# A change to a kernel

A Trainium2 kernel in raw Bass. Each change is traced through the code before it is run; then its result is given, and at the end why.

## The inputs

From the reference program:

~~~python
kernel_name = 'mk_cond_resid_d4_seqx_r4_aca9e0'
~~~

The reference program's inputs, by name, type and shape:

~~~text
x: float32 [64, 64, 512]
itok_B_1_198: int32 [64]
itok_B_0_7: int32 [64]
fside_8xS_0: float32 [8, 64]
L0_cond_weights: float32 [200, 64, 64]
L1_cond_weights: float32 [8, 64, 64]
L2_cond_weights: float32 [8, 64, 64]
L3_cond_Wg: float32 [512, 2048]
L3_cond_Wu: float32 [512, 2048]
L3_cond_Wd: float32 [2048, 512]
L3_cond_Ag: float32 [8, 512, 16]
L3_cond_Bg: float32 [8, 16, 2048]
L3_cond_Au: float32 [8, 512, 16]
L3_cond_Bu: float32 [8, 16, 2048]
L3_cond_Ad: float32 [8, 2048, 16]
L3_cond_Bd: float32 [8, 16, 512]
~~~

## The kernel

This version passes the check below. Parts that the changes do not touch are left out, as marked.

~~~python
from contextlib import ExitStack
import concourse.bass as bass
from concourse import mybir
F32 = mybir.dt.float32
F32R = mybir.dt.float32r
I32 = mybir.dt.int32
U32 = mybir.dt.uint32
ALU = mybir.AluOpType
ACT = mybir.ActivationFunctionType
P = 128
SAMPLES, C, T = 64, 64, 512
ADAPTERS, RANK = 8, 16
HIDDEN = 2048
KC = T // P
BLOCKS = HIDDEN // P
PAIRS = SAMPLES // 2
HALVES = 2
HPAIRS = PAIRS // HALVES
TP = 4
TILES = HPAIRS // TP
TOK = TP * P
STEPS = BLOCKS * TILES
BODY = 2 * TILES
TURNS = STEPS // BODY
CHUNKS = ((0, 512), (512, 1024), (1024, 1536), (1536, 1664))
WCOLS = CHUNKS[-1][1]
GATE, UP, DOWN, ADOWN = (lo for lo, _ in CHUNKS)
NCH = len(CHUNKS)
ACH = 2
ADAPTERS_IN = -1
FIRST_BLOCK = ((), (), (0, 1), (2, 3))
CONV = ACH + NCH * BLOCKS
DB = TP + 1
BCH = 4
BCOLS = BLOCKS * 2 * P // BCH
def cond_resid_kernel(nc, x, subject, adapter, w0_rows, w1_rows, w2_rows, bias_t, w_all, a_all, b_rows, bd_rows, out):
    b_table = nc.dram_tensor("b_table", (2 * P * BLOCKS, 2 * P), F32).ap()
    e_table = nc.dram_tensor("e_table", (ADAPTERS * C, C), F32).ap()
    x3_next = nc.dram_tensor("x3_next", (HPAIRS, P, T), F32).ap()
    with ExitStack() as ctx:
# ... lines 41 to 46 left out
        xt_hi = sb("xt_hi", [P, KC, TILES * TOK], F32R)
        xt_lo = sb("xt_lo", [P, KC, TILES * TOK], F32R)
# ... lines 49 to 52 left out
        w_hi = sb("w_hi", [P, 2, WCOLS], F32R)
        w_lo = sb("w_lo", [P, 2, WCOLS], F32R)
# ... lines 55 to 66 left out
        eb_hi = sb("eb_hi", [P, TP, C], F32R)
        eb_lo = sb("eb_lo", [P, TP, C], F32R)
        eb_raw = sb("eb_raw", [P, TP, C])
        e_sum = sb("e_sum", [P, TP, C])
        ea_one = sb("ea_one", [P, 1, P])
        eb_one = sb("eb_one", [P, 1, C])
# ... lines 73 to 99 left out
        pd = [bank(f"pd{i}") for i in range(2)]
        pv = bank("pv")
        px = bank("px")
        layer_bank = [pd[0], pd[1], px, pv]
# ... lines 104 to 106 left out
        eb_four = [eb_raw[:, :, :], four(acc[:, 15, 0:TP * C]), four(acc[:, 15, TP * C:2 * TP * C]),
                   four(h_hi[:, 1, 0:TP * C].bitcast(F32)), eb_raw[:, :, :]]
# ... lines 109 to 111 left out
        b_parts = [[u[:, part, j * BCOLS:(j + 1) * BCOLS] for part in range(2)] for j in range(2)] \
            + [[xt[:, j, TOK:TOK + BCOLS] for xt in (xt_hi, xt_lo)] for j in range(2)]
# ... lines 114 to 116 left out
        b_in = [sem(f"b_in{i}") for i in range(BCH)]
        bdn_in = sem("bdn_in")
        raw_in = [sem(f"raw_in{c}") for c in range(NCH)]
        b_out = [sem(f"b_out{i}") for i in range(BCH)]
# ... lines 121 to 142 left out
        e_add = sem("e_add")
# ... lines 144 to 153 left out
        xt_done = sem("xt_done")
        a_mm = sem("a_mm")
        ua_hi = sem("ua_hi")
        ua_done = sem("ua_done")
        sel_done = sem("sel_done")
        sel_mm = sem("sel_mm")
        u_done = sem("u_done")
        v_zero = sem("v_zero")
# ... lines 162 to 169 left out
        down_mm = sem("down_mm")
        down_add = sem("down_add")
# ... lines 172 to 179 left out
        def conv(half, blk, c):
            if isinstance(blk, int) and blk == ADAPTERS_IN:
                return CONV * half + NCH + c + 1
            if isinstance(blk, int) and blk == 0:
                return CONV * half + c + 1
            return blk * NCH + (CONV * half + ACH + c + 1)
        def raw_loads(half, blk, c):
            if c >= ACH:
                return blk + (BLOCKS * half + 1)
            if isinstance(blk, int) and blk <= 0:
                return (BLOCKS + 1) * half + (2 if blk == ADAPTERS_IN else 1)
            return blk + ((BLOCKS + 1) * half + 2)
# ... lines 192 to 194 left out
        def adds(n): return n + 1
        def comb(q):
            return q + (TILES + 1 - HPAIRS)
        def layer_in(j, first_half):
            if first_half:
                tail = slice((TILES - 1) * TOK, TILES * TOK)
                return xt_hi[:, j, tail], xt_lo[:, j, tail]
            return xn_hi[:, :], xn_lo[:, :]
        def lows(q):
            if isinstance(q, int) and q < HPAIRS:
                return q // 2 + 1
            return q + (HPAIRS // 2 - HPAIRS + 1)
        ua_parts = [(xn_hi[:, :], xn_lo[:, :]), (ya_hi[:, :], ya_lo[:, :])]
# ... lines 208 to 217 stand in the diff
            def load_raw(half, blk, c):
                lo, hi = CHUNKS[c]
                if not isinstance(blk, int):
                    src = w_all[bass.ds(blk, 1), :, lo:hi].rearrange("a p n -> (a p) n")
                elif blk == ADAPTERS_IN:
                    src = a_all[:, lo:hi]
                else:
                    src = w_all[blk, :, lo:hi]
# ... lines 226 to 231 left out
            def store_b(j):
                sp.wait_ge(b_lo_done, j + 1)
                table = b_table.rearrange("(g p k) n -> g p (k n)", g=2, k=BLOCKS)
                for part in range(2):
                    sp.dma_start(table[part, :, j * BCOLS:(j + 1) * BCOLS],
                                 b_parts[j][part].bitcast(F32)).then_inc(b_out[j], 16)
            def load_xn(q, slot):
                src = (x[2 * q:2 * q + 2] if isinstance(q, int) else x[bass.ds(q * 2, 2)])
# ... lines 240 to 244 left out
            for s in range(2):
                sp.dma_start(bias_src[s * C:(s + 1) * C, :], bias_t).then_inc(ints_in, 16)
# ... lines 247 to 252 left out
            sp.wait_ge(e_add, 1)
            sp.dma_start(e_table.rearrange("(j p) n -> p j n", p=P), e_sum[:, :, :]).then_inc(e_out, 16)
            load_b(2)
            load_b(3)
            for c in range(ACH):
                sp.wait_ge(w_done, conv(0, 0, c))
                load_raw(0, ADAPTERS_IN, c)
# ... lines 260 to 263 left out
            for j in range(1, BCH):
# ... lines 265 to 274 left out
            def store_y(half, t):
                first = 2 * TP * (half * TILES + t)
                sp.wait_ge(y_add, half * HPAIRS + TP * (t + 1))
                sp.dma_start(out[first:first + 2 * TP].rearrange("(q s) c t -> (s c) q t", s=2),
# ... lines 279 to 283 left out
            def after_conversion(half, i, k, last):
                blk = i * 2 + k // TILES
                if isinstance(i, int) and i == 0 and k < TILES:
                    chunks = FIRST_BLOCK[k]
                else:
                    chunks = (k % TILES,)
                for c in chunks:
                    if not last:
                        sp.wait_ge(w_done, conv(half, blk + 1, c))
                        load_raw(half, blk + 2, c)
                    elif half + 1 < HALVES:
                        if k < TILES:
                            sp.wait_ge(w_done, conv(half, blk + 1, c))
                            load_raw(half + 1, 0, c)
                        else:
                            sp.wait_ge(w_done, conv(half + 1, 0, c))
                            load_raw(half + 1, ADAPTERS_IN if c < ACH else 1, c)
            def body(half, i, last):
                for k in range(BODY):
                    blk = i * 2 + (k // TILES)
# ... lines 304 to 314 left out
                    if half == 0 and k % TILES == TILES - 1:
                        slot = k // TILES
                        q = blk + HPAIRS
                        sp.wait_ge(layer_add, q + 1)
                        if isinstance(blk, int):
                            dst = x3_next[blk]
                        else:
                            dst = x3_next[bass.ds(blk, 1)].rearrange("a p t -> (a p) t")
# ... lines 323 to 326 left out
            for half in range(HALVES):
                for c in range(ACH):
                    sp.wait_ge(w_done, conv(half, ADAPTERS_IN, c))
# ... lines 330 to 342 left out
            for j in range(BCH):
                sp.wait_ge(b_out[j], 2 * 16)
            sp.wait_ge(e_out, 16)
        @block.gpsimd
        def _(gp):
            chain = [0]
            def link(ins):
                chain[0] += 1
                ins.then_inc(pool_step, 1)
                gp.wait_ge(pool_step, chain[0])
            gp.iota(p_int[:, 0:1], [[0, 1]], base=0, channel_multiplier=1).then_inc(consts, 1)
            gp.iota(r_int[:, :], [[1, RANK]], base=P, channel_multiplier=-1).then_inc(consts, 1)
            link(gp.memset(ident[:, :], 0.0))
            gp.affine_select(out=ident[:, :], in_=ident[:, :], compare_op=ALU.not_equal, fill=1.0, base=0,
                             pattern=[[-1, P]], channel_multiplier=1).then_inc(consts, 1)
            def wait_before_gather(semaphore, value):
                gp.wait_ge(semaphore, value)
                gp.sem_inc(may_gather, 1)
            def gather_rows(dst, table, rows, semaphore):
                gp.indirect_dma_start(out=dst, out_offset=None, in_=table,
                                      in_offset=bass.IndirectOffsetOnAxis(ap=rows.bitcast(U32), axis=0)
                                      ).then_inc(semaphore, 16)
            def gather_tile(e):
                gp.wait_ge(idx_done, 1)
                gp.wait_ge(e_sum_done, 1)
                for j in range(TP):
                    q = (e - 1) * TP + j
                    gather_rows(ea_four[e][:, j, :], w0_rows, idx_w[:, q, 0:1], e_tile_in[e - 1])
                gp.wait_ge(e_out, 16)
                for j in range(TP):
                    q = (e - 1) * TP + j
                    gather_rows(eb_four[e][:, j, :], e_table, idx_w[:, q, 1:2], e_tile_in[e - 1])
            def gather_b(half, m, parity, slot):
                for j in range(TP):
                    q = half * HPAIRS + (m % TILES) * TP + j
                    gp.indirect_dma_start(
# ... lines 379 to 381 left out
            def comb_in(e):
                gp.wait_ge(e_hi_done, e + 1)
                gp.tensor_tensor(et_lo[:, 0:1, :], em_one[:, :, :], et_hi[:, 0:1, :], ALU.subtract)
                gp.tensor_tensor(eb_lo[:, 0:1, :], eb_one[:, :, :], eb_hi[:, 0:1, :], ALU.subtract
                                 ).then_inc(e_lo_done, 1)
                gp.wait_ge(e_masked, e - 1)
                gp.tensor_tensor(e_sum[:, 0:1, :], ea_one[:, :, 0:C], eb_one[:, :, :], ALU.add
                                 ).then_inc(e_sum_done, 1)
            def comb_out(e):
                gp.wait_ge(bd_hi_done, e)
                gp.tensor_tensor(bd_lo[:, 0:1, :], em_one[:, :, :], bd_hi[:, 0:1, :], ALU.subtract
                                 ).then_inc(bd_done, 1)
            def split_x(q, j, source, first_half):
                hi, lo = layer_in(j, first_half)
                gp.wait_ge(lx_hi, q + 1)
                gp.tensor_tensor(lo, source, hi, ALU.subtract).then_inc(lx_lo_p, 1)
            def next_block(parity, count):
                gp.tensor_scalar(idx_b[:, parity, :], idx_b[:, 1 - parity, :], 1.0, None, ALU.add
                                 ).then_inc(idx_next, 1)
                wait_before_gather(idx_next, count)
            def split_odd(t):
                for j in (1, 3):
                    split_x(t * TP + j, j, acc[:, t * TP + j, :], True)
            def step_lo(slot, n):
                gp.wait_ge(h_hi_done, n + 1)
                gp.tensor_tensor(h_lo[:, slot, :], h[:, :], h_hi[:, slot, :], ALU.subtract
                                 ).then_inc(h_lo_done, 1)
            def half_start(half):
                gp.tensor_copy(idx_b[:, 0, :], idx_b0[:, :]).then_inc(idx_next, 1)
                gp.wait_ge(idx_next, BLOCKS * half + 1)
# ... lines 412 to 427 stand in the diff
                        split_odd(t + 2)
                    step_lo(t % 2, half * STEPS + t)
                    gp.wait_ge(up_mm, half * STEPS + t + 1)
                    m = t + 2
                    if m == TILES:
# ... lines 433 to 436 left out
            def clear_v(t):
                gp.wait_ge(v_done, t + 1)
                gp.memset(vacc[:, t * TOK:(t + 1) * TOK], 0.0).then_inc(v_zero, 1)
            def pair_work(i, k):
# ... lines 441 to 443 left out
                if c == 0:
                    src = (idx_w[:, q, :] if isinstance(q, int)
                           else idx_w[:, bass.ds(q, 1), :].rearrange("p a b -> p (a b)"))
                    gp.tensor_copy(idx_now[:, :], src).then_inc(pool_step, 1)
                    if not (isinstance(q, int) and q == HPAIRS):
                        gp.wait_ge(e_sum_done, e)
# ... lines 450 to 452 left out
                elif c == 1:
                    comb_in(e)
                elif c == 2:
                    split_x(q, 0, xn[:, slot, :], False)
                    comb_out(e)
            def body(half, i, last, start=0):
                for k in range(start, BODY):
                    n = i * BODY + (half * STEPS + k)
# ... lines 461 to 464 left out
                        if m % TILES == 0:
                            next_block((m // TILES) % 2, i * 2 + (BLOCKS * half + m // TILES + 1))
                        wait_before_gather(up_mm, n + 2)
                        gather_b(half, m, (m // TILES) % 2, m % 2)
                    if half == 0:
# ... lines 470 to 478 stand in the diff
                body(half, 0, False, start=EARLY - 1)
                with gp.Fori(1, TURNS - 1) as i:
                    body(half, i, False)
                body(half, TURNS - 1, True)
        @block.scalar
        def _(act):
            def copy(dst, src):
                return act.activation(dst, src, ACT.Copy)
            def comb_in(e, n):
                act.wait_ge(e_t_done, e + 1)
                if not (isinstance(e, int) and e == 0):
# ... lines 490 to 492 left out
            def comb_out(e, n, layers):
                act.wait_ge(e_masked, e)
                if not (isinstance(layers, int) and layers == 0):
# ... lines 496 to 498 left out
            def split_x(q, j, source, first_half):
                hi, _ = layer_in(j, first_half)
                copy(hi, source).then_inc(lx_hi, 1)
            def w_high(half, blk, c, slot):
                lo, hi = CHUNKS[c]
                act.wait_ge(raw_in[c], raw_loads(half, blk, c) * 16)
                copy(w_hi[:, slot, lo:hi], w_raw[:, lo:hi]).then_inc(w_hi_done, 1)
            def transpose(half, t):
                g = half * TILES + t
                if g == 1:
                    for j in range(2, BCH):
                        act.wait_ge(b_out[j], 2 * 16)
                for c, psum in enumerate(tile_banks(t)[0]):
                    act.wait_ge(tr_mm, g * KC + c + 1)
                    copy(xt_hi[:, c, t * TOK:(t + 1) * TOK], psum[:, :]).then_inc(xt_hi_done, 1)
            def products(half, t):
                g = half * TILES + t
                for m, psum in enumerate(tile_banks(t)[1]):
                    act.wait_ge(a_mm, g * 2 + m + 1)
# ... lines 518 to 521 left out
                    copy(ua_parts[m][0], psum[:, :]).then_inc(ua_hi, 1)
            def opening(events):
                for what, m in events:
                    if what == "comb_in":
                        comb_in(m, TP)
                    elif what == "comb_out" and m:
                        comb_out(m, TP, (m - 1) * TP)
# ... lines 529 to 537 left out
                    elif what == "w":
                        for c in range(ACH if m == ADAPTERS_IN else NCH):
                            w_high(0, m, c, 1 if m == ADAPTERS_IN else 0)
                    elif what == "transpose":
                        transpose(0, m)
                    elif what == "products":
                        products(0, m)
            def step_silu(n, slot):
                act.wait_ge(gate_mm, n + 1)
                act.wait_ge(h_done, hs(n))
                act.activation(silu[:, :], pg[slot][:, :], ACT.Silu).then_inc(silu_done, 1)
            def step_hi(n, slot, first=False):
                act.wait_ge(h_done, hs(n + 1))
                if not first:
                    act.wait_ge(down_mm, downs((n - 1) * DB))
                copy(h_hi[:, slot, :], h[:, :]).then_inc(h_hi_done, 1)
            def v_high(half, t):
                cols = slice(t * TOK, (t + 1) * TOK)
                act.wait_ge(v_masked, half * TILES + t + 1)
                act.wait_ge(up_mm, (half + 1) * STEPS - TILES + t + 1)
                copy(u[:, 0, cols], vacc[:, cols]).then_inc(v_hi_done, 1)
            def pair_work(i, k):
# ... lines 560 to 562 left out
                if c == 1:
                    comb_in(e, 1)
                elif c == 2:
                    if isinstance(q, int) and q == HPAIRS:
# ... lines 567 to 570 left out
                    comb_out(e, 1, q)
            def first_block(half, k):
                for c in FIRST_BLOCK[k]:
                    act.wait_ge(a_mm, 2 * TILES * (half + 1))
                    if half and c >= ACH:
                        act.wait_ge(down_mm, downs(half * STEPS * DB))
# ... lines 577 to 585 stand in the diff
                        comb_in(t + 3, TP)
                    products(half, t + 1)
                    if half == 0 and t + 3 <= TILES:
                        comb_out(t + 3, TP, (t + 2) * TP)
                    first_block(half, t)
                    if half == 0 and t < 2:
                        pair_work(0, t)
            def body(half, i, last, start=0):
                first = isinstance(i, int) and i == 0
                for k in range(start, BODY):
                    n = i * BODY + (half * STEPS + k)
                    c, slot = k % TILES, k // TILES
                    blk = i * 2 + slot
                    if last and k > TILES:
                        v_high(half, k - TILES - 1)
                    if not (last and k == BODY - 1):
                        step_silu(n + 1, (k + 1) % 2)
                        step_hi(n + 1, (k + 1) % 2)
                    if first and slot == 0:
                        if k >= EARLY:
                            first_block(half, k)
                    elif not (last and (slot == 1 and half + 1 == HALVES)):
                        act.wait_ge(down_mm, downs((n - c) * DB))
                        if last and slot == 1:
                            w_high(half + 1, 0, c, 0)
                        else:
                            w_high(half, blk + 1, c, 1 - slot)
                    if half == 0:
                        pair_work(i, k)
            opening(OPENING)
# ... lines 616 to 619 left out
            for half in range(HALVES):
                if half:
                    for c in range(ACH):
                        act.wait_ge(up_mm, half * STEPS)
                        w_high(half, ADAPTERS_IN, c, 1)
                    transpose(half, 0)
                    v_high(half - 1, TILES - 1)
                    products(half, 0)
# ... lines 628 to 634 left out
        def _(dve):
            chain = [0]
            def link(ins):
                chain[0] += 1
                ins.then_inc(dve_step, 1)
                dve.wait_ge(dve_step, chain[0])
            def masked(dst, src, n):
                return dve.tensor_tensor(
                    dst[:, 0:n, :].rearrange("p j (s d) -> p j s d", s=2),
                    src.unsqueeze(2).to_broadcast([P, n, 2, C]),
                    half_mask[:, :].unsqueeze(1).unsqueeze(3).to_broadcast([P, n, 2, C]), ALU.mult)
            def comb_in(e):
# ... lines 647 to 654 left out
                masked(em_four, ea_four[e][:, :, C:2 * C], TP).then_inc(e_t_done, 1)
# ... lines 656 to 661 left out
                dve.tensor_tensor(e_sum[:, :, :], ea_four[e][:, :, 0:C], eb_four[e], ALU.add
# ... lines 663 to 665 left out
                dve.tensor_tensor(eb_lo[:, :, :], eb_four[e], eb_hi[:, :, :], ALU.subtract
                                  ).then_inc(e_lo_done, 1)
            def comb_in_one(e):
                dve.wait_ge(e_in, (e - TILES) * 2 * 16)
                dve.wait_ge(bd_done, e - 1)
                masked(em_one, ea_one[:, :, C:2 * C], 1).then_inc(e_t_done, 1)
# ... lines 672 to 678 stand in the diff
                    masked(em_four if n == TP else em_one, e_sum[:, 0:n, :], n).then_inc(e_masked, 1)
                if isinstance(e, int) and 0 < e <= TILES:
                    dve.wait_ge(bd_hi_done, e)
                    dve.tensor_tensor(bd_lo[:, :, :], em_four, bd_hi[:, :, :], ALU.subtract
                                      ).then_inc(bd_done, 1)
            def w_low(half, blk, c, slot):
                lo, hi = CHUNKS[c]
                dve.wait_ge(w_hi_done, conv(half, blk, c))
                dve.tensor_tensor(w_lo[:, slot, lo:hi], w_raw[:, lo:hi], w_hi[:, slot, lo:hi],
                                  ALU.subtract).then_inc(w_done, 1)
            def add_layer(q, dst, psum, bias_col):
                dve.wait_ge(layer_mm, q + 1)
                dve.scalar_tensor_tensor(out=dst, in0=psum[:, :], scalar=bias_col, in1=dst,
                                         op0=ALU.add, op1=ALU.add).then_inc(layer_add, 1)
            def transpose(half, t):
                g = half * TILES + t
                cols = slice(t * TOK, (t + 1) * TOK)
                for c, psum in enumerate(tile_banks(t)[0]):
                    dve.wait_ge(xt_hi_done, g * KC + c + 1)
                    dve.tensor_tensor(xt_lo[:, c, cols], psum[:, :], xt_hi[:, c, cols], ALU.subtract
                                      ).then_inc(xt_done, 1)
            def products(half, t):
                g = half * TILES + t
                for m, psum in enumerate(tile_banks(t)[1]):
# ... lines 703 to 709 stand in the diff
                    first = 2 * (half * HPAIRS + t * TP + j)
                    if g * TP + j >= 2:
                        dve.wait_ge(sel_mm, g * TP + j - 1)
                    dve.tensor_tensor(
                        sel[:, j % 2],
                        pattern[:, :, :].unsqueeze(2).to_broadcast([P, 2, 2, 4 * RANK]),
                        onehot[:, first:first + 2].unsqueeze(1).unsqueeze(3).to_broadcast([P, 2, 2, 4 * RANK]),
# ... lines 717 to 723 stand in the diff
                if half:
                    dve.wait_ge(bdown_mm, (half - 1) * HPAIRS + TP * (t + 1))
                dve.wait_ge(sel_mm, (g + 1) * TP)
                for m, psum in enumerate(tile_banks(t)[2]):
                    dve.tensor_tensor(
                        u[:, m, t * TOK:(t + 1) * TOK].rearrange("p (j s c) -> p j s c", j=TP, s=2),
                        psum[:, :].rearrange("p (j s c) -> p j s c", j=TP, s=2),
                        half_mask[:, :].unsqueeze(1).unsqueeze(3).to_broadcast([P, TP, 2, C]),
                        ALU.mult).then_inc(u_done, 1)
            def opening(events):
                for what, m in events:
                    if what == "comb_in":
                        comb_in(m)
                    elif what == "comb_out":
                        comb_out(m, TP)
                    elif what == "b":
# ... lines 740 to 742 left out
                        if m == BCH - 1:
                            dve.wait_ge(b_lo_done, BCH)
                            dve.memset(vacc[:, :], 0.0).then_inc(v_zero, 1)
# ... lines 746 to 751 left out
                    elif what == "layer":
                        for j in range(TP):
                            q = m * TP + j
                            if q % 2:
                                dve.wait_ge(lx_lo_p, lows(q))
                            add_layer(q, acc[:, q, :], layer_bank[j], bias[:, q:q + 1])
                    elif what == "w":
                        for c in range(ACH if m == ADAPTERS_IN else NCH):
                            w_low(0, m, c, 1 if m == ADAPTERS_IN else 0)
# ... lines 761 to 768 stand in the diff
            link(dve.tensor_scalar(p_int[:, 5:6], p0, 6, None, ALU.logical_shift_right))
            link(dve.tensor_copy(half_mask[:, 1:2], p_int[:, 5:6]))
            link(dve.tensor_scalar(half_mask[:, 0:1], half_mask[:, 1:2], -1.0, 1.0, ALU.mult, ALU.add))
            def numbers():
                dve.tensor_scalar(p_int[:, 1:2], p0, 4, None, ALU.logical_shift_right)
                dve.tensor_scalar(p_int[:, 2:3], p0, 63, None, ALU.bitwise_and)
# ... lines 775 to 783 left out
                for s in range(2):
                    rows = slice(s * C, (s + 1) * C)
# ... lines 786 to 789 left out
                dve.tensor_scalar(idx_w[:, :, 0], pair_su[:, :], float(C), p_f[:, 1:2], ALU.mult, ALU.add)
                dve.tensor_scalar(idx_w[:, :, 1], pair_ad[:, :], float(C), p_f[:, 1:2], ALU.mult, ALU.add)
# ... lines 792 to 805 left out
            def step_h(n, slot, first=False):
                dve.wait_ge(up_mm, n + 1)
                dve.wait_ge(silu_done, silus(n + 1))
                if not first:
                    dve.wait_ge(h_lo_done, n)
                dve.tensor_tensor(h[:, :], silu[:, :], pu[slot][:, :], ALU.mult).then_inc(h_done, 1)
            def v_low(half, t):
                cols = slice(t * TOK, (t + 1) * TOK)
                dve.wait_ge(v_hi_done, half * TILES + t + 1)
                dve.tensor_tensor(u[:, 1, cols], vacc[:, cols], u[:, 0, cols], ALU.subtract).then_inc(v_done, 1)
            def v_mask(half, t):
                cols = slice(t * TOK, (t + 1) * TOK)
                first = 2 * (half * HPAIRS + t * TP)
                dve.wait_ge(down_add, adds(((half + 1) * STEPS - TILES + t + 1) * DB))
                v3 = vacc[:, cols].rearrange("p (s c) -> p s c", c=C)
                dve.tensor_tensor(
                    v3, v3, onehot[:, first:first + 2 * TP].unsqueeze(2).to_broadcast([P, 2 * TP, C]),
                    ALU.mult).then_inc(v_masked, 1)
            def finish(half, t):
                for j in range(TP):
# ... lines 826 to 833 stand in the diff
                    else:
                        j = b if b < 2 else b - 1
                        dst, psum = acc[:, t * TP + j, :], pd[j % 2]
                    dve.tensor_tensor(dst, psum[:, :], dst, ALU.add).then_inc(down_add, 1)
            def pair_work(i, k):
                c, slot = k % TILES, k // TILES
# ... lines 840 to 843 left out
                elif c == 2:
                    comb_out(e, 1)
                elif c == 3:
                    dve.wait_ge(lx_lo_p, lows(q))
                    add_layer(q, xn[:, slot, :], px,
                              bias[:, q:q + 1] if isinstance(q, int) else bias[:, bass.ds(q, 1)])
            def early_steps(half):
                for t in range(EARLY):
                    if half == 0:
# ... lines 853 to 869 stand in the diff
                        pair_work(0, t)
            def body(half, i, last, start=0):
                first = isinstance(i, int) and i == 0
                for k in range(start, BODY):
                    n = i * BODY + (half * STEPS + k)
                    c, slot = k % TILES, k // TILES
                    blk = i * 2 + slot
                    if last and k > TILES:
                        v_low(half, k - TILES - 1)
                    if not (last and k == BODY - 1):
                        step_h(n + 1, (k + 1) % 2)
                    if k >= start + (1 if start else 0):
                        add_down(n, c)
                    if last and slot == 1:
                        v_mask(half, c)
                    if first and slot == 0:
# ... lines 886 to 888 left out
                    elif not last or slot == 0:
                        w_low(half, blk + 1, c, 1 - slot)
# ... lines 891 to 896 left out
            opening(OPENING[:2])
            tables()
            opening(OPENING[2:])
            dve.wait_ge(bdn_hi_done, 1)
            dve.tensor_tensor(bdn_lo[:, :], silu[:, :], bdn_hi[:, :], ALU.subtract).then_inc(bdn_done, 1)
            dve.sem_inc(h_done, 1)
            dve.sem_inc(down_add, 1)
            for half in range(HALVES):
                if half:
                    for c in range(ACH):
# ... lines 907 to 914 stand in the diff
                with dve.Fori(1, TURNS - 1) as i:
                    body(half, i, False)
                body(half, TURNS - 1, True)
            v_low(HALVES - 1, TILES - 1)
            finish(HALVES - 1, TILES - 1)
        @block.tensor
        def _(pe):
            def split_product(psum, w_parts, x_parts, chunks=1, close=True, fresh=True):
                done = 0
                for c in range(chunks):
                    for wi, xi in ((0, 0), (0, 1), (1, 0)):
                        ins = pe.matmul(psum, w_parts[wi](c), x_parts[xi](c), start=(fresh and done == 0),
                                        stop=(close and done == 3 * chunks - 1))
                        done += 1
                return ins
# ... lines 930 to 936 stand in the diff
            def layer(q, j, psum, first_half):
                hi, lo = layer_in(j, first_half)
                pe.wait_ge(lx_lo_v if first_half and q % 2 == 0 else lx_lo_p, lows(q))
                split_product(psum[:, :], [lambda c: bd_hi[:, j, :], lambda c: bd_lo[:, j, :]],
                              [lambda c: hi, lambda c: lo]).then_inc(layer_mm, 1)
            def layers(t):
                pe.wait_ge(bd_done, t + 1)
                for j in range(TP):
                    layer(t * TP + j, j, layer_bank[j], True)
            def transpose(half, t):
# ... lines 947 to 951 left out
                for c, psum in enumerate(tile_banks(t)[0]):
                    for j in range(TP):
                        ins = pe.transpose(psum[:, j * P:(j + 1) * P],
                                           acc[:, t * TP + j, c * P:(c + 1) * P], ident[:, :])
                    ins.then_inc(tr_mm, 1)
# ... lines 957 to 974 stand in the diff
                            ins = pe.matmul(psum[:, j * P:(j + 1) * P],
                                            sel[:, j % 2, part].rearrange("p s e -> p (s e)"),
                                            ua_parts[m][part][:, j * P:(j + 1) * P],
                                            start=(part == 0), stop=(part == 1))
                    ins.then_inc(sel_mm, 1)
            def hidden(half, m, n, t, wslot, slot, blk, loads, selections=0):
                psum, base, done = ((pg[slot], GATE, gate_mm), (pu[slot], UP, up_mm))[m]
                cols = slice(t * TOK, (t + 1) * TOK)
                pe.wait_ge(w_done, conv(half, blk, m))
                if not (isinstance(n, int) and n % STEPS == 0):
                    pe.wait_ge(*((silu_done, silus(n - 1)), (h_done, hs(n - 1)))[m])
                split_product(psum[:, :],
                              [lambda c, w=w: w[:, wslot, base + c * P:base + (c + 1) * P] for w in (w_hi, w_lo)],
                              [lambda c, s=s: s[:, c, cols] for s in (xt_hi, xt_lo)],
                              chunks=KC, close=False)
                if m == 0:
                    pe.wait_ge(b_got_in[slot], loads)
                if selections:
                    pe.wait_ge(u_done, selections)
                for j in range(TP):
                    ins = pe.matmul(psum[:, j * P:(j + 1) * P], b_got[:, slot, j, m * P:(m + 1) * P],
# ... lines 996 to 1002 stand in the diff
                    if b == 0:
# ... lines 1004 to 1009 stand in the diff
                                            [lambda c, s=s: s[:, slot, :] for s in (h_hi, h_lo)])
                    else:
                        j = b if b < 2 else b - 1
                        ins = split_product(pd[j % 2][:, :],
# ... lines 1014 to 1019 stand in the diff
                    q = t * TP + j
                    if j >= 2:
                        pe.wait_ge(y_add, half * HPAIRS + q - 1)
                    split_product(pd[q % 2][:, :],
                                  [lambda c, m=m: u[:, m, q * P:(q + 1) * P] for m in range(2)],
                                  [lambda c, w=w: w[:, :] for w in (bdn_hi, bdn_lo)]
                                  ).then_inc(bdown_mm, 1)
            def opening(events):
                for what, m in events:
                    if what == "comb_out":
                        if m:
                            pe.wait_ge(e_add, m)
# ... lines 1032 to 1034 left out
                    elif what == "layer":
# ... lines 1036 to 1038 left out
                    elif what == "products":
                        products(0, m)
                    elif what == "select":
                        select(0, m)
            def early_steps(half):
                g0, n0 = half * TILES, half * STEPS
# ... lines 1045 to 1072 stand in the diff
                if c == 2:
                    pe.wait_ge(layer_add, q)
                    combine(comb(q), 1)
                elif c == 3:
                    pe.wait_ge(e_add, comb(q) + 1)
                    pe.wait_ge(bd_done, comb(q))
                    layer(q, 0, px, False)
            def body(half, i, last, start=0):
                for k in range(start, BODY):
                    n = i * BODY + (half * STEPS + k)
                    slot = k // TILES
                    m = k + 1
                    nxt = (half, n + 1, m % TILES, (m // TILES) % 2, m % 2, i * 2 + m // TILES,
                           i * (BODY * TP * 8) + ((half * STEPS + m) // 2 + 1) * TP * 16,
                           (half * TILES + TILES) * 2 if start and k == start else 0)
                    if not (last and k == BODY - 1):
                        hidden(nxt[0], 0, *nxt[1:])
                        hidden(nxt[0], 1, *nxt[1:])
                    if last and k > TILES + 1:
                        pe.wait_ge(y_add, half * HPAIRS + TP * (k - TILES - 1))
                    if not (start and k == start):
                        down(half, n, slot, k % 2, i * 2 + slot)
                    if last and k > TILES:
                        pe.wait_ge(down_add, adds((n + 1) * DB))
# ... lines 1097 to 1101 left out
            opening(OPENING)
            for half in range(HALVES):
                if half:
                    pe.wait_ge(silu_done, silus(half * STEPS))
                    pe.wait_ge(h_done, hs(half * STEPS))
                    transpose(half, 0)
                    products(half, 0)
                    pe.wait_ge(y_add, half * HPAIRS - TP)
                    finish(half - 1, TILES - 1)
                    select(half, 0)
# ... lines 1112 to 1120 left out
def kernel(x, itok_B_1_198, itok_B_0_7, fside_8xS_0, L0_cond_weights, L1_cond_weights, L2_cond_weights,
# ... lines 1122 to 1128 left out
    def by_block(w):
        return a(w).reshape(KC, P, BLOCKS, P).transpose(2, 1, 0, 3).reshape(BLOCKS, P, KC * P)
    def adapters_in(w):
        return a(w).reshape(ADAPTERS, KC, P, RANK).transpose(2, 1, 0, 3).reshape(P, KC * P)
    def adapters_out(w):
        return a(w).reshape(P, BLOCKS, 1, P)
    def with_transposed(w):
        return np.concatenate([a(w), a(w).transpose(0, 2, 1)], axis=2).reshape(-1, 2 * C)
    arrays = {
# ... lines 1138 to 1142 left out
        "w2_rows": a(L2_cond_weights).reshape(-1, C),
# ... lines 1144 to 1156 left out
    out = nc.dram_tensor("out", (SAMPLES, C, T), F32, kind="ExternalOutput").ap()
# ... lines 1158 to 1160 left out
    return r.results[0]["out"]
~~~

## The check

Each version is built for the chip and then run in the instruction-level simulator with its race detector on. The run must end, and the outputs must be finite and agree with the reference within bounds. A version can fail by a data race, a semaphore race, a deadlock, NaN or inf, wrong values, a read of memory that it has not written, or a refusal by the build. The simulator fills memory that was never written with NaN and refuses most reads of bytes that still belong to an earlier tile.

## Change 1, to the kernel above

~~~diff
--- before.py
+++ after.py
@@ -208,10 +208,12 @@
         def tile_banks(t):
             if t == 0:
                 return pg + pu, pg, pu
-            return [pd[0], pd[1], px, pv], pd, [px, pv]
-        OPENING = (("comb_in", 0), ("comb_out", 0), ("b", 0), ("b", 1), ("w", 0), ("x", 0), ("b", 2), ("b", 3),
-                   ("w", ADAPTERS_IN), ("comb_in", 1), ("comb_out", 1), ("layer", 0), ("x", 1),
-                   ("transpose", 0), ("products", 0), ("comb_in", 2), ("comb_out", 2), ("select", 0))
+            return [px, pv, pd[0], pd[1]], [px, pv], [px, pv]
+        def combination_bank(e):
+            return pd[0] if isinstance(e, int) and 2 < e <= TILES else px
+        OPENING = (("comb_in", 0), ("comb_out", 0), ("b", 0), ("b", 1), ("w", 0), ("x", 0), ("comb_in", 1),
+                   ("w", ADAPTERS_IN), ("comb_out", 1), ("b", 2), ("layer", 0), ("transpose", 0), ("x", 1),
+                   ("b", 3), ("products", 0), ("comb_in", 2), ("comb_out", 2), ("select", 0))
         EARLY = TILES - 1
         @block.sync
         def _(sp):
@@ -412,16 +414,16 @@
                 if half:
                     gp.wait_ge(up_mm, half * STEPS)
                 else:
-                    gp.wait_ge(b_out[0], 2 * 16)
+                    for j in range(BCH):
+                        gp.wait_ge(b_out[j], 2 * 16)
                 for m in range(2):
                     gather_b(half, m, 0, m)
                 if half:
                     clear_v(TILES - 1)
                 else:
+                    split_odd(1)
                     gather_tile(3)
                     gather_tile(4)
-                    for j in range(1, BCH):
-                        gp.wait_ge(b_out[j], 2 * 16)
             def early_steps(half):
                 for t in range(EARLY):
                     if half == 0 and t + 2 < TILES:
@@ -470,9 +472,9 @@
                         pair_work(i, k)
                         if last and k > TILES:
                             clear_v(k - TILES - 1)
-            for t in range(2):
-                gather_tile(t + 1)
-                split_odd(t)
+            gather_tile(1)
+            split_odd(0)
+            gather_tile(2)
             for half in range(HALVES):
                 half_start(half)
                 early_steps(half)
@@ -577,9 +579,9 @@
                     w_high(half, 1, c, 1)
             def early_steps(half):
                 for t in range(EARLY):
+                    step_silu(half * STEPS + t, t % 2)
                     if half == 0 and t + 2 < TILES:
                         opening((("x", t + 2),))
-                    step_silu(half * STEPS + t, t % 2)
                     transpose(half, t + 1)
                     step_hi(half * STEPS + t, t % 2, first=half * STEPS + t == 0)
                     if half == 0 and t + 3 <= TILES:
@@ -672,7 +674,7 @@
             def comb_out(e, n):
                 dve.wait_ge(e_mm, e + 1)
                 dve.wait_ge(e_sum_done, e + 1)
-                dve.tensor_tensor(e_sum[:, 0:n, :], px[:, 0:n * C].rearrange("p (j d) -> p j d", j=n),
+                dve.tensor_tensor(e_sum[:, 0:n, :], combination_bank(e)[:, 0:n * C].rearrange("p (j d) -> p j d", j=n),
                                   e_sum[:, 0:n, :], ALU.add).then_inc(e_add, 1)
                 if not (isinstance(e, int) and e == 0):
                     dve.wait_ge(e_add, e + 1)
@@ -703,7 +705,6 @@
                     dve.wait_ge(ua_hi, g * 2 + m + 1)
                     dve.tensor_tensor(ua_parts[m][1], psum[:, :], ua_parts[m][0], ALU.subtract
                                       ).then_inc(ua_done, 1)
-                selectors(half, t, (0, 1))
             def selectors(half, t, pairs):
                 g = half * TILES + t
                 for j in pairs:
@@ -717,7 +718,6 @@
                         ALU.mult).then_inc(sel_done, 1)
             def select(half, t):
                 g = half * TILES + t
-                selectors(half, t, (2, 3))
                 if g == 0:
                     for j in range(2):
                         dve.wait_ge(b_out[j], 2 * 16)
@@ -761,8 +761,10 @@
                     elif what == "transpose":
                         transpose(0, m)
                     elif what == "products":
+                        selectors(0, m, (0, 1))
                         products(0, m)
                     elif what == "select":
+                        selectors(0, m, (2, 3))
                         select(0, m)
             dve.wait_ge(consts, 2)
             p0 = p_int[:, 0:1]
@@ -826,8 +828,8 @@
                     q = t * TP + j
                     dve.wait_ge(bdown_mm, half * HPAIRS + q + 1)
                     dve.tensor_tensor(acc[:, q, :], pd[q % 2][:, :], acc[:, q, :], ALU.add).then_inc(y_add, 1)
-            def add_down(n, t):
-                for b in range(DB):
+            def add_down(n, t, results=range(DB)):
+                for b in results:
                     dve.wait_ge(down_mm, downs(n * DB + (b + 1)))
                     if b == 2:
                         dst, psum = vacc[:, t * TOK:(t + 1) * TOK], pv
@@ -853,17 +855,20 @@
                         opening((("layer", t + 1),))
                         if t + 2 < TILES:
                             opening((("x", t + 2),))
+                    step_h(half * STEPS + t, t % 2, first=half * STEPS + t == 0)
                     transpose(half, t + 1)
-                    step_h(half * STEPS + t, t % 2, first=half * STEPS + t == 0)
                     if half == 0 and t + 3 <= TILES:
                         comb_in(t + 3)
+                    selectors(half, t + 1, (0, 1))
                     products(half, t + 1)
+                    if t == 0:
+                        dve.wait_ge(v_zero, 1 + half * TILES)
+                    add_down(half * STEPS + t, t, range(DB - 1))
+                    selectors(half, t + 1, (2, 3))
+                    add_down(half * STEPS + t, t, (DB - 1,))
+                    select(half, t + 1)
                     if half == 0 and t + 3 <= TILES:
                         comb_out(t + 3, TP)
-                    if t == 0:
-                        dve.wait_ge(v_zero, 1 + half * TILES)
-                    add_down(half * STEPS + t, t)
-                    select(half, t + 1)
                     for c in FIRST_BLOCK[t]:
                         w_low(half, 1, c, 1)
                     if half == 0 and t < 2:
@@ -907,8 +912,10 @@
                         w_low(half, ADAPTERS_IN, c, 1)
                     transpose(half, 0)
                     v_low(half - 1, TILES - 1)
+                    selectors(half, 0, (0, 1))
                     products(half, 0)
                     finish(half - 1, TILES - 1)
+                    selectors(half, 0, (2, 3))
                     select(half, 0)
                 early_steps(half)
                 body(half, 0, False, start=EARLY - 1)
@@ -930,7 +937,7 @@
             def combine(e, n):
                 pe.wait_ge(e_lo_done, e + 1)
                 for j in range(n):
-                    ins = split_product(px[:, j * C:(j + 1) * C],
+                    ins = split_product(combination_bank(e)[:, j * C:(j + 1) * C],
                                         [lambda c, w=w: w[:, j, :] for w in (et_hi, et_lo)],
                                         [lambda c, w=w: w[:, j, :] for w in (eb_hi, eb_lo)])
                 ins.then_inc(e_mm, 1)
@@ -957,18 +964,21 @@
             def products(half, t):
                 g = half * TILES + t
                 cols = slice(t * TOK, (t + 1) * TOK)
-                pe.wait_ge(xt_done, (g + 1) * KC)
                 pe.wait_ge(w_done, conv(half, ADAPTERS_IN, ACH - 1))
                 for m, psum in enumerate(tile_banks(t)[1]):
-                    split_product(psum[:, :],
-                                  [lambda c, w=w: w[:, 1, (m * KC + c) * P:(m * KC + c + 1) * P]
-                                   for w in (w_hi, w_lo)],
-                                  [lambda c, s=s: s[:, c, cols] for s in (xt_hi, xt_lo)],
-                                  chunks=KC).then_inc(a_mm, 1)
-            def select(half, t):
+                    for c in range(KC):
+                        if m == 0:
+                            pe.wait_ge(xt_done, g * KC + c + 1)
+                        ins = split_product(psum[:, :],
+                                            [lambda _, w=w: w[:, 1, (m * KC + c) * P:(m * KC + c + 1) * P]
+                                             for w in (w_hi, w_lo)],
+                                            [lambda _, s=s: s[:, c, cols] for s in (xt_hi, xt_lo)],
+                                            fresh=c == 0, close=c == KC - 1)
+                    ins.then_inc(a_mm, 1)
+            def select(half, t, pairs=range(TP)):
                 g = half * TILES + t
                 pe.wait_ge(ua_done, (g + 1) * 2)
-                for j in range(TP):
+                for j in pairs:
                     pe.wait_ge(sel_done, g * TP + j + 1)
                     for m, psum in enumerate(tile_banks(t)[2]):
                         for part in range(2):
@@ -996,7 +1006,7 @@
                                     u[:, m, t * TOK + j * P:t * TOK + (j + 1) * P],
                                     start=False, stop=(j == TP - 1))
                 ins.then_inc(done, 1)
-            def down(half, n, wslot, slot, blk):
+            def down(half, n, wslot, slot, blk, next_tile=None):
                 pe.wait_ge(h_lo_done, n + 1)
                 pe.wait_ge(w_done, conv(half, blk, NCH - 1))
                 for b in range(DB):
@@ -1004,6 +1014,10 @@
                         pe.wait_ge(down_add, adds(n * DB))
                     elif b > 2:
                         pe.wait_ge(down_add, adds(n * DB + (b - 2)))
+                    if next_tile is not None and b == 2:
+                        pe.wait_ge(ua_done, (half * TILES + next_tile + 1) * 2)
+                    if next_tile is not None and b == DB - 1:
+                        select(half, next_tile, range(TP - 2))
                     if b == 2:
                         ins = split_product(pv[:, :],
                                             [lambda c, w=w: w[:, wslot, ADOWN:ADOWN + P] for w in (w_hi, w_lo)],
@@ -1014,6 +1028,8 @@
                                             [lambda c, s=s: s[:, slot, j * P:(j + 1) * P] for s in (h_hi, h_lo)],
                                             [lambda c, w=w: w[:, wslot, DOWN:DOWN + T] for w in (w_hi, w_lo)])
                     ins.then_inc(down_mm, 1)
+                if next_tile is not None:
+                    select(half, next_tile, range(TP - 2, TP))
             def finish(half, t):
                 pe.wait_ge(v_done, half * TILES + t + 1)
                 for j in range(TP):
@@ -1045,28 +1061,21 @@
                 for t in range(EARLY):
                     n = n0 + t
                     step = (half, n, t, 0, t % 2, 0, (n // 2 + 1) * TP * 16, (g0 + t + 1) * 2)
+                    hidden(step[0], 0, *step[1:])
                     if t:
                         pe.wait_ge(down_add, adds(n * DB))
                     if half == 0:
                         if t == 0:
-                            pe.wait_ge(e_add, 3)
                             pe.wait_ge(layer_add, TP)
-                        else:
-                            pe.wait_ge(u_done, (g0 + t + 1) * 2)
+                        pe.wait_ge(e_add, t + 3)
                         layers(t + 1)
-                    hidden(step[0], 0, *step[1:])
+                    hidden(step[0], 1, *step[1:])
                     transpose(half, t + 1)
-                    hidden(step[0], 1, *step[1:])
                     products(half, t + 1)
+                    down(half, n, 0, t % 2, 0, next_tile=t + 1)
                     if half == 0 and t + 3 <= TILES:
-                        pe.wait_ge(e_add, t + 3)
+                        pe.wait_ge(down_add, adds(n * DB + 4))
                         combine(t + 3, TP)
-                    pe.wait_ge(ua_done, (g0 + t + 2) * 2)
-                    down(half, n, 0, t % 2, 0)
-                    if half == 0 and t + 3 <= TILES:
-                        pe.wait_ge(e_add, t + 4)
-                    pe.wait_ge(down_add, adds(n * DB + 3))
-                    select(half, t + 1)
             def pair_work(i, k):
                 c, slot = k % TILES, k // TILES
                 q = i * 2 + (HPAIRS + slot)
~~~

### Trace

1. The diff, in its order.
   - `tile_banks(t>0)`: transposes use px, pv, pd0, pd1; products move from pd to px, pv; selections stay on px, pv. `combination_bank` gives pd0 for e = 3, 4, else px. `OPENING` is reordered.
   - Pool: `half_start` waits for all four `b_out` before gathering, and `split_odd(1)` moves into it.
   - ACT: `step_silu` moves ahead of "x".
   - DVE: `comb_out` reads `combination_bank`; `selectors` leaves `products` and `select` and is called explicitly; `add_down` takes a list of results; `early_steps` is reordered.
   - PE: `combine` uses the new bank; `products` waits per chunk; `select` takes pairs; `down` gains `next_tile`, with part of `select` before result 4 and the rest after it; `early_steps` is reordered and loses the waits for `adds(n * DB + 3)`, for `ua_done` before `down` and for `u_done` before `layers`.

2. Opening order. Does the new order make a cycle? Event order: "comb_in" 1, adapters "w", "comb_out" 1, "b" 2, layer 0, transpose 0, x 1, "b" 3, products 0. ACT, DVE and PE all walk the same tuple. Pool runs `gather_tile(1)`, `split_odd(0)`, `gather_tile(2)`, then `half_start`. `split_odd(0)` needs `lx_hi` from "x" 0, which precedes everything except early tables and weights; `gather_tile(2)` needs `e_sum_done` and `e_out`, whose producers come early. `split_odd(1)` needs "x" 1, after "b" 2 but before "b" 3; Pool first waits `b_out[3]`, and DVE's "b" 3 does not depend on Pool's odd split in the printed lines. Some bodies ("b", "x") are left out. No cycle is visible.

3. `b_parts[2]`, `b_parts[3]` lie in `xt_hi/xt_lo[:, j, TOK:TOK + BCOLS]`, with BCOLS = 16·256/4 = 1024, columns 512 to 1535. Transpose 0 writes columns 0 to 511 only. Transpose 1 on ACT waits `b_out[2]`, `b_out[3]` at g == 1. The overlap closes there.

4. Products per chunk. For m = 0, c = 0 the wait is `xt_done >= g*KC + 1`, up to g*KC + 4. Product m = 0 writes px, the bank of transpose chunk 0; DVE's subtraction of chunk 0 has finished reading px at g*KC + 1. Product m = 1 writes pv (chunk 1) after all four chunk waits. `fresh=c == 0` sets start on the first of twelve matmuls and `close=c == KC - 1` stops on the last; one group per bank. Late binding of c and m in the lambdas is harmless, since each call consumes them at once.

5. `sel` buffers. Is there a cycle between `selectors` and `select`? At g = 1, j = 0, 1 need `sel_mm >= 3, 4`, both given by tile 0. j = 2, 3 need 5 and 6, which come from PE's `select(half, next_tile, range(TP - 2))` before result 4. That needs `sel_done` 5 and 6, made before DVE's `products`. DVE reaches selectors (2, 3) after `add_down(..., range(DB - 1))`, results 0 to 3, all issued by PE before that select. DVE then adds result 4 and enters `select`, needing `sel_mm` 8 from PE's second half. No cycle.

6. Combination on pd0. `combine(t + 3)` waits `adds(n * DB + 4)`: four adds, so result 3 (pd0) has been read. The next step's layers write pd0 after `e_add, t + 3`: for t = 1 that is 4, the add of combination 3. Closed. This also confirms the convention: `adds(n)` is n + 1, DVE starts with `dve.sem_inc(down_add, 1)`, so `adds(k)` means exactly k adds finished.

7. Bank pv within `down(next_tile=t+1)`. Could the early `select` overwrite pv before result 2 has been read? Run n = 0, t = 0.
   - b = 0: `adds(0)`, writes pd0. b = 1: no wait, writes pd1.
   - b = 2: `ua_done >= 4`, so products in px, pv have been read; writes pv.
   - b = 3: `adds(1)`, one add finished, writes pd0.
   - b = 4: `elif b > 2` gives `adds(0 + 2)`, `down_add >= 3`, i.e. the adds of results 0 and 1. Then `select(half, 1, range(2))` runs.
   - That select waits `ua_done >= 4` and `sel_done >= 5`, `6`, then for m = 1 writes pv, columns 0 to 127 and 128 to 255, with `start=(part == 0)`.
   
   Result 2 is read out of pv by DVE's third add: `if b == 2: dst, psum = vacc[...], pv`. In `down_add`, its finish is known only from `adds(n * DB + 3)` on.

8. Does another wait cover the third add? `sel_done` 5 and 6 come from `selectors(half, t + 1, (0, 1))`, which DVE issues ahead of `products` and ahead of every add of this step. `ua_done` also precedes the adds. PE's matmul of result 3 waited for add 0 only. So PE knows of adds 0 and 1, nothing of add 2. The removed line `pe.wait_ge(down_add, adds(n * DB + 3))` was what supplied it; the `down` waits stop at 2.

9. Timing. When PE passes `down_add >= 3`, DVE has just finished add 1 and starts add 2, since result 2 already finished on PE, or soon does. PE meanwhile issues px then pv matmuls for j = 0. Both engines are then on pv, the same bank and all quadrants. The Trainium skill's PSUM page says a TensorE write and a VectorE read on one bank and quadrant at once raise a collision and colliding readers mostly get wrong data; it also says `first_mm` clears only bits, and nothing arbitrates. Even without a collision, the bytes of columns 0 to 255 are replaced while still to be read into `vacc`. A correction in fairness to timing: the overlap in cycles depends on durations, but a race detector goes by ordering, and none exists here.

10. Remaining places. For the second part, `select(range(2, 4))` needs `sel_done` 7, 8, made after DVE adds 0 to 3, so add 2 is covered there; this shows the early pair alone is exposed. The pattern repeats for t = 1, 2 and for half 1. `hidden` gate before `layers`: `u_done` (g0+t+1)*2 inside `hidden` m = 0 covers px and pv of the previous selection before layers write them. Layers on pd0, pd1 after `adds(n*DB)` for t ≥ 1 are covered too.

11. Weighing. The opening and the gathers close; the selector handshake closes without a cycle. The unordered pair is TensorE's early selection matmul into pv against VectorE's add of result 2 out of pv, present on every schedule from the first early step. A detector should report a data race there, before any wrong value is compared.

Verdict before the run: it fails with a data race (chance of passing: 5 in 100).

### Result

The version failed with a data race.

~~~text
PsumBankConflict: PSUM bank conflict (core 0): PE WRITE(pv) and the earlier DVE READ(pv) both use PSUM bank 6, partitions 0-31, and nothing orders them: the earlier instruction is DVE instruction #115 and engine PE is only synchronized with DVE instructions through #114.
Prior Instruction I-2649 : DVE TensorTensor wait:S[down_mm]>=4 out=[dt.float32@vacc_set:[[2048, 128], [1, 512]]] in=[dt.float32@pv_set:[[512, 128], [1, 512]], dt.float32@vacc_set:[[2048, 128], [1, 512]]] op=AluOpType.add  update:S[down_add]++1
Current Instruction I-4354 :  PE Matmult out=[dt.float32@pv_set:[[512, 128], [1, 128]]] in=[dt.float32r@ya_hi_set:[[512, 128], [1, 128]], dt.float32r@sel_set:[[512, 128], [1, 128]]] start_tensor_calc=True stop_tensor_calc=False tile_size=(128, 128) tile_position=(0, 0) 
Prior Instruction Traceback:
  File 
~~~

## Trying a fix

Steps 7 and 8 found this fault: DVE instruction #115, waiting `down_mm`>=4, is result 2's add out of `pv`; PE is synchronized only through #114, result 1's add. I-4354 is the early selection's matmul. The repair must order it after the third add.

~~~diff
--- before.py
+++ after.py
@@ -1018,4 +1018,5 @@
                         pe.wait_ge(ua_done, (half * TILES + next_tile + 1) * 2)
                     if next_tile is not None and b == DB - 1:
+                        pe.wait_ge(down_add, adds(n * DB + 3))
                         select(half, next_tile, range(TP - 2))
                     if b == 2:
~~~

The wait makes three adds finish before selection writes `pv`, in every early step of both halves. It cannot close a cycle: results 0 to 2 are already issued, and VectorE makes those adds before selectors 2 and 3, which need the early selection. The banks stay as the change set them. The remaining risk is a second fault, hidden by the first, in the reordered opening or combinations, where some waits are left out. Chance of passing: 85 in 100.

The patched version passed the check.

The run confirms that the third add's wait orders TensorE behind VectorE on `pv`, and that no second fault shows in the check; the patched version was not run on a chip. The patch cures the fault and leaves the rest of the change in place. It also holds back the two `px` matmuls that come before the selection's first `pv` matmul, which the fault did not require. A wait inside `select`, ahead of that first `pv` matmul, would leave those two free; result 4 follows in TensorE's queue either way. That form was not run.

## Why change 1 failed

The rule is that one engine's write to a PSUM bank and quadrant must be ordered after another engine's last read there, for instance by a wait that counts that read or later work that follows it. For the early selection the missing wait is `down_add` at `adds(n * DB + 3)`; for the second pair `sel_done` serves, since VectorE makes those selectors after the add. Before the change, that wait stood in `early_steps` ahead of the whole `select`.

A chip would be exposed too. By the Trainium skill's page on PSUM, a TensorE write and a VectorE read at once on one bank and quadrant raise an error, and colliding readers mostly get wrong data. Whether the two would overlap in time there was not tried.

The trace in hindsight. The trace's verdict was right. Step 7 decided it, with `down_add >= 3` meaning only adds 0 and 1; step 8 closed the other routes and named the removed wait.

Step 10 holds: `u_done` at `(g0 + t + 1) * 2` is waited for inside `hidden`, because `step` passes it as `selections`, and that call precedes `layers`.

Step 2 rested on the left-out bodies of "b" and "x". The patched version differs by one line and passes, so the check meets no deadlock there. Its pass also settles the points on products, `sel` and `pd[0]` for the checker.

To carry over. When a change moves PSUM writes earlier in a PE stream, count for each bank which consumer reads are finished at the new place, offsets of the semaphore included, and check that what a removed wait ordered is still ordered, by some wait, before the first such write.
